# A change to a kernel

A Trainium2 kernel in raw Bass. Each change is traced through the code before it is run; then its result is given, and at the end why.

## The inputs

From the reference program:

~~~python
kernel_name = 'mk_xattn_ffn_d1_seqx_r8_b8fdf1'
~~~

The reference program's inputs, by name, type and shape:

~~~text
x: float32 [64, 64, 128]
ctx_1024: float32 [64, 64, 128]
L0_xattn_Wq: float32 [128, 128]
L0_xattn_bq: float32 [128]
L0_xattn_Wkv: float32 [256, 128]
L0_xattn_bkv: float32 [256]
L0_xattn_q_gamma: float32 [8]
L0_xattn_k_gamma: float32 [8]
L0_ffn_w1: float32 [128, 512]
L0_ffn_b1: float32 [512]
L0_ffn_w2: float32 [512, 128]
L0_ffn_b2: float32 [128]
~~~

## The kernel

This version passes the check below. Parts that the changes do not touch are left out, as marked.

~~~python
from contextlib import ExitStack
import numpy as np
import concourse.bass as bass
from concourse import mybir
F32 = mybir.dt.float32
F16 = mybir.dt.float16
I32 = mybir.dt.int32
I16 = mybir.dt.int16
U16 = mybir.dt.uint16
ALU = mybir.AluOpType
ACT = mybir.ActivationFunctionType
AX = mybir.AxisListType
P = 128
BATCH, SEQ, DIM = 64, 64, 128
TOKENS = BATCH * SEQ
HEADS, DH = 16, 8
FF = 512
TILES = TOKENS // P
STEPS = TILES // 2
PAIRS = HEADS // 2
ROWS = 32
KT = HEADS * ROWS // P
SIDE = 2 * HEADS * ROWS
K_BASE = SIDE + ROWS
VW = 16
VB = 5
GT = 4
GROUPS = TILES // GT
GTOK = GT * P
CH = FF // P
UNITS = 2
UW = CH // UNITS * GTOK
SAFE_SCORE = 60.0
LOWEST_SHIFT = -60000.0
X_POW = 5
Y_LAST = STEPS - 6
X_AT, Y_AT = 4 * HEADS, 4 * HEADS + 2
RC = 4 * HEADS + 4
LN_EPS = 1e-5
RMS_EPS = 1.1920928955078125e-07
FIX = 256.0
ROUND = 12582912.0
SEG = 64
SHIFT = 10
def xattn_ffn(nc, x_d, ctx_d, wq_d, bq_d, wkv_d, bkv_d, gq_d, gk_d, w1_d, b1_d, w2_d, b2_d, out_d):
# ... lines 46 to 49 left out
    w2_v = w2_d.rearrange("(c p) d -> p c d", p=P)
    def runs(n, count):
        return not isinstance(n, int) or 0 <= n < count
    ctx = ExitStack()
    with ctx:
        def sb(name, shape, dt=F32):
            return ctx.enter_context(nc.sbuf_tensor(name, shape, dt))
        def ps(name, shape, dt=F32):
            return ctx.enter_context(nc.psum_tensor(name, shape, dt))
# ... lines 59 to 84 left out
        BR = 96
# ... lines 86 to 107 left out
        def side(buf, which):
            return parts[buf][:, K_BASE * which:K_BASE * which + SIDE]
        def slot(buf, which, n):
            return side(buf, which).rearrange("p (g s d) -> p g s d", s=4, d=DH)[:, :, n, :]
        def both(buf, offset, stride):
            return parts[buf][:, offset:offset + 2 * stride].rearrange("p (w r) -> p w r", w=2)[:, :, 0:SIDE].rearrange(
                "p w (g s d) -> p w g s d", s=4, d=DH)
# ... lines 115 to 118 left out
        def probs_of(s):
            return probs[2 if s == STEPS - 1 else s % 2]
        v_blank = sb("v_blank", [P, 2 * VW])
        v_blk = [sb(f"v_blk{k}", [P, 4, PAIRS, 2, VW]) for k in range(VB)]
# ... lines 123 to 148 left out
        banks_p = ps("banks_p", [P, 2048])
# ... lines 150 to 158 left out
        def bank_s(i):
            return banks_s[i // 2][:, 512 * (i % 2):512 * (i % 2 + 1)]
# ... lines 161 to 177 left out
        S = {n: ctx.enter_context(nc.semaphore(n)) for n in names}
        def wait(eng, name, value):
            if not isinstance(value, int) or value > 0:
                eng.wait_ge(S[name], value)
        def wait_alone(eng, name, value):
            wait(eng, name, value)
            if not isinstance(value, int):
                eng.nop(nofuse=True)
        block = ctx.enter_context(nc.Block())
        SAFE_BITS = int(np.float32((SAFE_SCORE / DH) ** 2).view(np.int32))
        def kvT(c, gg):
            return (bank_qk, bank_o)[c][:, 64 * gg:64 * gg + 64].rearrange("p (i f d) -> p f i d", f=2, d=DH)
        def guarded(eng, tile_stages, before=None):
            eng.wait_ge(S["bound_sq_ready"], 1)
            bits = eng.value_load(bound_sq[0:1, 0:1].bitcast(I32))
            with eng.If(bits > SAFE_BITS):
                if before is not None:
                    before()
                with eng.Fori(0, TILES) as t:
                    tile_stages(t)
                eng.wait_ge(S["g_done"], TILES + 1)
        def segment(u):
            return split[u][:].bitcast(I16).rearrange("p (n w) -> p n w", w=2)[:, :, 1]
        def fraction(u):
            return split[u][:].bitcast(U16).rearrange("p (n w) -> p n w", w=2)[:, :, 0]
        def tok(step_or_group, tile, tiles_per):
            return bass.ds((step_or_group * tiles_per + tile) * P, P)
        @block.sync
        def _(sp):
            def load_x(s):
                wait(sp, f"x_loaded{s % 2}", s // 2 * 16)
                sp.dma_start(x_all[:, bass.ds(s * 2 * P, 2 * P)].rearrange("p (t d) -> p t d", t=2),
                             x_tok[:, bass.ds(s * 2, 2), :]).then_inc(S[f"x_loaded{s % 2}"], 16)
            def load_c(s, par):
                wait(sp, f"c_loaded{par}", s // 2 * 16)
                wait(sp, "c_free", s * 16 if not isinstance(s, int) or s > 1 else 0)
                sp.dma_start(c_in[par][:], c_tok[:, bass.ds(s * 2, 2), :]).then_inc(S[f"c_loaded{par}"], 16)
            load_x(0)
# ... lines 216 to 223 left out
            def guard(t):
                sp.wait_ge(S["g_done"], t + 1)
                sp.dma_start(x_guard[:], x_tok[:, t, :]).then_inc(S["g_loaded"], 16)
                sp.dma_start(c_guard[:], c_tok[:, t, :]).then_inc(S["g_loaded"], 16)
            def turn_parts(s):
                sp.wait_ge(S["hi_ready"], s + 1)
                sp.wait_ge(S["shift_ready"], s + 1)
                sp.wait_ge(S["lo_ready"], s + 1)
                wait(sp, "scores_ready", 4 * (s - 1))
                for which in range(2 if s < STEPS - 1 else 1):
                    sp.dma_start_transpose(partsT[s % 2][:, which, :, :, :].rearrange("p t k n -> p (t k) n"),
                                           side(s % 2, which)).then_inc(S[f"parts_t{s % 2}"], 16)
# ... lines 236 to 240 left out
            for s in range(STEPS):
                if runs(s + 5, STEPS):
                    load_x(s + 5)
                if runs(s + 3, STEPS):
                    load_c(s + 3, (s + 1) % 2)
                if s == 9:
# ... lines 247 to 260 left out
        def _(pool):
# ... lines 262 to 275 left out
            def centre(out, x, mean, n, done):
                return g.tensor_tensor(out[:, :, 0:DIM - 1], x.rearrange("p (t d) -> p t d", t=n)[:, :, 0:DIM - 1],
                                       mean.to_broadcast([P, n, DIM - 1]), ALU.subtract).then_inc(S[done], 1)
            def scale(out, by, n, done):
                return g.tensor_tensor(out[:, :, 0:DIM - 1], out[:, :, 0:DIM - 1],
                                       by.unsqueeze(2).to_broadcast([P, n, DIM - 1]), ALU.mult).then_inc(S[done], 1)
            def centre_x(s):
                wait(pool, "ln_stats", s + 1)
                wait(pool, "in_t", s - 1)
                centre(xn[s % 2][:], x_all[:, s * 2 * P:(s + 1) * 2 * P], stats[(s - 3) % 2][:, 0:2, 1:2], 2, "xn_centred")
# ... lines 286 to 294 left out
            def scale_x(s):
                if s < X_POW:
                    pool.wait_ge(S["x_rstd"], s + 1)
                    by = x_rstd_t[:]
                else:
                    pool.wait_ge(S["rms_ready"], s - 1)
                    by = rms_inv[s % 2][:, X_AT:X_AT + 2]
                pool.wait_ge(S["xn_centred"], s)
                scale(xn[s % 2][:], by, 2, "xn_ready")
            def rate_y(s):
                wait(pool, "ln2_stats", s + 1)
                wait(pool, "y_rstd", s - Y_LAST - 1)
                g.tensor_scalar(var_eps[:, 2:4], stats[s % 2][:, 2:4, 2], 1.0 / DIM, LN_EPS, ALU.mult, ALU.add).then_inc(S["y_var"], 1)
                pool.wait_ge(S["y_var"], s - Y_LAST)
                wait(pool, "xn2_ready", 2 * (s - 1))
                g.tensor_tensor(y_rstd_t[s % 2][:], var_eps[:, 2:4], minus_half[:, 2:4], ALU.pow).then_inc(S["y_rstd"], 1)
            def variances(i):
                first, last = 0, 2
                if runs(i + 5, STEPS):
                    wait(pool, "ln_stats", i + 6)
                else:
                    first = 2
                if runs(i - 2, STEPS):
                    wait(pool, "ln2_stats", i - 1)
                    last = 4
# ... lines 320 to 322 left out
            def shift(s):
                if s == 0:
                    pool.wait_ge(S["parts_zeroed"], 6)
                wait(pool, f"parts_t{s % 2}", 32 * (s // 2))
                g.tensor_copy(slot(s % 2, 0, 3)[:, :, 0].rearrange("p (t k i) -> p t k i", t=2, i=4),
                              minus_max[:, s * 2 * HEADS:(s + 1) * 2 * HEADS].rearrange("p (t i k) -> p t k i", t=2, i=4)).then_inc(S["shift_ready"], 1)
            def lows(s):
                wait(pool, "hi_ready", s + 1)
                wait(pool, f"parts_t{s % 2}", 32 * (s // 2))
                g.tensor_tensor(low_slot[s % 2], qk_hat[:].rearrange("p w t (h d) -> p w (t h) d", d=DH), high_slots[s % 2][:, :, :, 0, :],
                                ALU.subtract).then_inc(S["lo_ready"], 1)
            def residual(s):
                wait(pool, "attn_ready", s + 1)
                xs = x_all[:, bass.ds(s * 2 * P, 2 * P)]
                g.tensor_tensor(xs, xs, attn[:], ALU.add).then_inc(S["x1_ready"], 1)
            def opening(i):
                shift(i + 2)
                lows(i + 2)
                if i < 0:
                    centre_x(i + 5)
                    rate_x(i + 5)
                    scale_x(i + 5)
                else:
                    variances(i)
            def step(i):
                if runs(i - 2, STEPS):
                    residual(i - 2)
                lows(i + 2)
                variances(i)
                if runs(i + 4, STEPS):
                    centre_x(i + 4)
                    scale_x(i + 4)
                if runs(i + 3, STEPS):
                    shift(i + 3)
            rate_x(0)
            g.tensor_copy(ident16[:], ident[:]).then_inc(S["consts_ready"], 1)
            for s in (1, 2):
                centre_x(s)
                rate_x(s)
                scale_x(s)
            def clear_parts():
                g.memset(g_parts[:], 0.0).then_inc(S["g_cleared"], 1)
            def guard(t):
                wait_alone(pool, "g_moments", t + 1)
                g.tensor_scalar(g_var_eps[:], moments[:, :, 1], 1.0, LN_EPS, ALU.mult, ALU.add).then_inc(S["g_var"], 1)
                centre(xn_guard[:], x_guard[:], moments[:, :, 0:1], 1, "g_centred")
                pool.wait_ge(S["g_var"], t + 1)
                g.tensor_tensor(g_rstd[:], g_var_eps[:], minus_half[:, 0:1], ALU.pow).then_inc(S["g_rstd"], 1)
                pool.wait_ge(S["g_centred"], t + 1)
                pool.wait_ge(S["g_rstd"], t + 1)
                scale(xn_guard[:], g_rstd[:], 1, "g_xn")
            guarded(pool, guard, clear_parts)
            for i in range(-2, 1):
                opening(i)
            shift(3)
            for i in range(1, STEPS - 3):
                step(i)
            for s in range(STEPS - 5, STEPS - 3):
                residual(s)
                rate_y(s)
            def f_interpolate(gr, u):
                n = UNITS * gr + u
                wait(pool, "slope_done", n + 1)
                if gr + 1 < GROUPS:
                    wait(pool, "split_ready", n + UNITS + 1)
                else:
                    wait(pool, "actq1_ready", gr)
                g.tensor_tensor(y_raw[u][:], g_lo[n % 3][:], y_raw[u][:], ALU.add).then_inc(S[f"gelu{u}_done"], 1)
            residual(STEPS - 3)
            f_interpolate(0, 0)
            rate_y(STEPS - 3)
            residual(STEPS - 2)
            f_interpolate(0, 1)
            residual(STEPS - 1)
            for gr in range(1, GROUPS - 1):
                f_interpolate(gr, 0)
                if gr <= 2:
                    rate_y(STEPS - 3 + gr)
                f_interpolate(gr, 1)
            f_interpolate(GROUPS - 1, 0)
        @block.scalar
        def _(act):
            a = nc.scalar
            act.dma_start(wkv_raw[:], wkv_v).then_inc(S["wkv_loaded"], 16)
            act.dma_start(wq_raw[:], wq_d).then_inc(S["wq_loaded"], 16)
            for dst, src in ((gq_row[:], gq_d), (gk_row[:], gk_d)):
                act.dma_start(dst, src.unsqueeze(0)).then_inc(S["gammas_loaded"], 16)
            act.dma_start(bkv_row[:], bkv_d.unsqueeze(0)).then_inc(S["bkv_row_loaded"], 16)
            a.preload_act_table_set("natural_log_exp_and_others")
            def blank_v(k):
                if k == 2:
                    act.wait_ge(S["v_template"], 3)
                a.activation(v_blk[k][:].rearrange("p b q h e -> p (b q) (h e)"),
                             v_blank[:].unsqueeze(1).to_broadcast([P, 4 * PAIRS, 2 * VW]), ACT.Copy).then_inc(S["v_blanked"], 1)
            def copy_in(s):
                wait(act, "in_t", s + 1)
                wait(act, "v_proj", s)
                a.activation(xcT[:].rearrange("p a t n -> p (a t n)"), bank_in, ACT.Copy).then_inc(S["in_t_copied"], 1)
            def square(s):
                wait(act, "qk_proj", s + 1)
                wait(act, "ms_ready", s)
                a.activation(qk_sq[:].rearrange("p w t d -> p (w t d)"), bank_qk, ACT.Square).then_inc(S["qk_squared"], 1)
            def rms(s):
                wait(act, "ms_ready", s + 1)
                cols = X_AT if s < 3 else Y_AT if s < 5 else RC
                wait(act, "var_ready", s - 2)
                a.activation(ms_ln[:, 0:cols], ms[:, 0:cols], ACT.Ln, bias=rms_eps[:], scale=1.0 / DH).then_inc(S["ms_logged"], 1)
                wait(act, "ms_logged", s + 1)
                wait(act, "qk_normed", s - 1)
                if s >= X_POW:
                    wait(act, "xn_ready", s)
                wait(act, "xn2_ready", 2 * (s - 6))
                a.activation(rms_inv[s % 2][:, 0:cols], ms_ln[:, 0:cols], ACT.Exp, scale=-0.5).then_inc(S["rms_ready"], 1)
            def copy_outT(s):
                wait(act, "pv_done", s + 1)
                wait(act, "out_back", s)
                a.activation(outT[:].rearrange("p t g n -> p (t g n)"), bank_o, ACT.Copy).then_inc(S["outT_copied"], 1)
            def exps(s, i):
                wait(act, "scores_ready", 4 * s + i + 1)
                if s < STEPS - 1:
                    wait(act, "pv_done", s - 1)
                a.activation(probs_of(s)[i][:].rearrange("p t g n -> p (t g n)"), bank_s(i), ACT.Exp).then_inc(S["probs_ready"], 1)
            def step(i):
                if runs(i - 1, STEPS):
                    exps(i - 1, 0)
                    exps(i - 1, 1)
                if runs(i + 2, STEPS):
                    copy_in(i + 2)
                if runs(i - 1, STEPS):
                    exps(i - 1, 2)
                if runs(i - 2, STEPS):
                    copy_outT(i - 2)
                if runs(i - 1, STEPS):
                    exps(i - 1, 3)
                if runs(i + 2, STEPS):
                    square(i + 2)
                if runs(i + 2, STEPS):
                    rms(i + 2)
            blank_v(2)
            act.wait_ge(S["wkv_transposed"], 1)
            for gg in range(2):
                a.activation(wvT[:, :, :, gg, :], kvT(1, gg), ACT.Copy).then_inc(S["w_ready_act"], 1)
            def guard(t):
                act.wait_ge(S["g_in_t"], t + 1)
                a.activation(g_xcT[:].rearrange("p a n -> p (a n)"), g_in, ACT.Copy).then_inc(S["g_in_copied"], 1)
                act.wait_ge(S["g_qk"], t + 1)
                a.activation(g_sq[:, 0, :], g_q, ACT.Square).then_inc(S["g_squared"], 1)
                a.activation(g_sq[:, 1, :], g_qk[:, DIM:2 * DIM], ACT.Square).then_inc(S["g_squared"], 1)
                act.wait_ge(S["g_ms"], t + 1)
                a.activation(g_ms_ln[:], g_ms[:], ACT.Ln, bias=rms_eps[:], scale=1.0 / DH).then_inc(S["g_logged"], 1)
                act.wait_ge(S["g_logged"], t + 1)
                a.activation(g_rms_inv[:], g_ms_ln[:], ACT.Exp, scale=-0.5).then_inc(S["g_rms"], 1)
                act.wait_ge(S["g_parts_t"], t + 1)
                a.activation(g_partsT[:].rearrange("p w k n -> p w (k n)"), bank_turn.rearrange("p (w r) -> p w r", w=2), ACT.Copy).then_inc(S["g_parts_copied"], 1)
            act.wait_ge(S["setup_dve"], 5)
            copy_in(0)
            act.wait_ge(S["bkv_spread"], 1)
            kv = bkv_rep.rearrange("p (h d e) -> p h d e", d=DH, e=2)
            for gg in range(2):
                at = B_K + 64 * gg
                a.activation(b_rows[:, at:at + 64].rearrange("p (f i d) -> p f i d", f=2, d=DH),
                             kv[0:BR, 8 * gg:8 * gg + 8, :, 0].rearrange("p (i f) d -> p f i d", f=2), ACT.Copy).then_inc(S["bk_ready"], 1)
            for half in range(2):
                rows = slice(64 * half, 64 * half + 64)
                for gg in range(2):
                    a.activation(bv_rep[rows, :, gg, :], kv[rows, 8 * gg + half:8 * gg + 8:2, :, 1], ACT.Copy).then_inc(S["bv_ready"], 1)
            guarded(act, guard)
            square(0)
            rms(0)
            copy_in(1)
            blank_v(3)
            square(1)
            rms(1)
            copy_in(2)
            blank_v(4)
            square(2)
            rms(2)
            for i in range(1, STEPS - 2):
                step(i)
            def copy_x2(gr):
                wait(act, "x2_t", gr + 1)
                wait(act, "h_proj", UNITS * (gr - 1))
                a.activation(x2T[gr % 2][:], bank_in, ACT.Copy, scale=FIX).then_inc(S["x2_t_copied"], 1)
            def round_hidden(gr, u):
                n = UNITS * gr + u
                wait(act, "h_proj", n + 1)
                wait(act, "split_ready", n - 1)
                a.activation(hz[u][:], banks_s[u][:], ACT.Identity, bias=round_c[:]).then_inc(S["hz_ready"], 1)
            def gelu_low(gr, u):
                n = UNITS * gr + u
                wait(act, "split_ready", n + 1)
                if n >= 3:
                    wait(act, f"gelu{(n - 3) % 2}_done", (n - 3) // 2 + 1)
                a.activation(g_lo[n % 3][:], segment(u), ACT.Gelu, bias=gelu_low_at[:], scale=SEG / FIX).then_inc(S["glo_ready"], 1)
            def gelu_high(gr, u):
                n = UNITS * gr + u
                wait(act, "slope_done", n)
                if n == 0:
                    act.wait_ge(S["hz_first"], 1)
                a.activation(g_hi, segment(u), ACT.Gelu, bias=gelu_high_at[:], scale=SEG / FIX).then_inc(S["ghi_ready"], 1)
            def round_out_ff(gr):
                wait(act, "ff_proj", gr + 1)
                a.activation(bank_o, bank_o, ACT.Identity, bias=round_out[:]).then_inc(S["ffr_ready"], 1)
            def unit(stage, n):
                if n < UNITS * GROUPS:
                    stage(n // UNITS, n % UNITS)
            def group(gr):
                n = UNITS * gr
                unit(gelu_high, n + 1)
                if gr == 0:
                    copy_x2(2)
                unit(gelu_low, n + 2)
                if gr == 0:
                    copy_outT(STEPS - 2)
                if gr >= 1:
                    round_out_ff(gr - 1)
                unit(round_hidden, n + 3)
                unit(gelu_high, n + 2)
                if gr == 0:
                    copy_outT(STEPS - 1)
                unit(gelu_low, n + 3)
                unit(round_hidden, n + 4)
                if gr + 3 < GROUPS:
                    copy_x2(gr + 3)
            for i in range(2):
                exps(STEPS - 3, i)
            copy_x2(0)
            for i in range(2, 4):
                exps(STEPS - 3, i)
            act.wait_ge(S["k_turned"], 1)
            act.wait_ge(S["scores_ready"], 4 * (STEPS - 2))
            a.activation(partsT[1][:, 1, :, :, :].rearrange("p t k n -> p (t k n)"), bank_turn_k, ACT.Copy).then_inc(S["k_copied"], 1)
            for i in range(2):
                exps(STEPS - 2, i)
            copy_outT(STEPS - 4)
            for i in range(2, 4):
                exps(STEPS - 2, i)
            for i in range(4):
                exps(STEPS - 1, i)
            a.preload_act_table(ACT.Gelu)
            gelu_low(0, 0)
            gelu_high(0, 0)
            copy_outT(STEPS - 3)
            gelu_low(0, 1)
            round_hidden(1, 0)
            for gr in range(GROUPS):
                group(gr)
            for half in range(2):
                act.wait_ge(S["tail_proj"], half + 1)
                y = banks_s[0][:, GTOK * half:GTOK * half + 2 * DIM]
                a.activation(y, y, ACT.Identity, bias=round_out[:]).then_inc(S["tail_rounded"], 1)
        @block.vector
        def _(dve):
            v = nc.vector
            v.memset(warm_in[:], 1.0).then_inc(S["warm_set"], 1)
            for dst, value in ((rms_eps, RMS_EPS), (round_c, ROUND), (round_out, ROUND / FIX),
                               (gelu_low_at, 0.0), (gelu_high_at, SEG / FIX)):
                v.memset(dst[:], value).then_inc(S["setup_dve"], 1)
            v.memset(one_row[:], 1.0).then_inc(S["one_set"], 1)
            for ones in (xn[0][:, :, DIM - 1], xn[1][:, :, DIM - 1], xn_guard[:, :, DIM - 1], xn2_all[:].rearrange("p (t d) -> p t d", d=DIM)[:, :, DIM - 1]):
                v.memset(ones, 1.0).then_inc(S["setup_dve"], 1)
            v.memset(v_blank[:], 0.0).then_inc(S["v_template"], 1)
            for buf in range(2):
                for which in range(2):
                    v.memset(slot(buf, which, 3), 0.0).then_inc(S["parts_zeroed"], 1)
            v.memset(pick16[:], 0.0).then_inc(S["pick_set"], 1)
            v.memset(b_parts[:], 0.0).then_inc(S["b_zeroed"], 1)
            dve.wait_ge(S["v_template"], 1)
            for half in range(2):
# ... lines 592 to 600 left out
            def by_token(s):
                return x_all[:, bass.ds(s * 2 * P, 2 * P)].rearrange("p (t d) -> p d t", t=2)
            def ln_statistics(s):
                wait(dve, f"x_loaded{s % 2}", (s // 2 + 1) * 16)
                wait(dve, "xn_centred", s - 2)
                if s - 2 < X_POW:
                    wait(dve, "x_rstd", s - 1)
                else:
                    wait(dve, "var_ready", s - 1 - X_POW)
                v.bn_stats(stats[(s - 3) % 2][:, 0:2, :].rearrange("p t e -> p (t e)"), by_token(s)).then_inc(S["ln_stats"], 1)
            def ln2_statistics(s):
                wait(dve, "x1_ready", s + 1)
                wait(dve, "xn2_ready", 2 * (s - 1))
                v.bn_stats(stats[s % 2][:, 2:4, :].rearrange("p t e -> p (t e)"), by_token(s)).then_inc(S["ln2_stats"], 1)
            def norm_x2(s):
                if s <= Y_LAST:
                    wait(dve, "rms_ready", s + 6)
                    rs = rms_inv[(s + 5) % 2][:, Y_AT:RC]
                else:
                    wait(dve, "y_rstd", s - Y_LAST)
                    rs = y_rstd_t[s % 2]
# ... lines 622 to 625 left out
            def mean_square(s):
                wait(dve, "qk_squared", s + 1)
                wait(dve, "ms_logged", s)
                v.tensor_reduce(ms[:, 0:4 * HEADS], qk_sq[:].rearrange("p w t (h d) -> p (w t h) d", d=DH), AX.X, ALU.add).then_inc(S["ms_ready"], 1)
            def normalise(s):
                wait(dve, "rms_ready", s + 1)
                wait(dve, "v_proj", s + 1)
                wait(dve, "lo_ready", s)
                wait(dve, "hi_ready", s)
                v.tensor_tensor(qk_hat[:].rearrange("p w t (h d) -> p w (t h) d", d=DH),
                                qg_k.rearrange("p w (e d) -> p w e d", d=DH),
                                rms_inv[s % 2][:, 0:4 * HEADS].rearrange("p (w e) -> p w e", w=2).unsqueeze(3).to_broadcast([P, 2, 2 * HEADS, DH]), ALU.mult).then_inc(S["qk_normed"], 1)
            def highs(s):
                wait(dve, "qk_normed", s + 1)
                wait(dve, f"parts_t{s % 2}", 32 * (s // 2))
                hat = qk_hat[:].rearrange("p w t (h d) -> p w (t h) d", d=DH)
                v.tensor_copy(high_slots[s % 2], hat.unsqueeze(3).to_broadcast([P, 2, 2 * HEADS, 2, DH])).then_inc(S["hi_ready"], 1)
            def bias_v(s):
# ... lines 644 to 647 left out
                if s < 2:
                    dve.wait_ge(S["v_ones"], 2)
                else:
                    wait(dve, "v_blanked", min(s - 1, VB - 2))
                for half in range(2):
# ... lines 653 to 657 left out
            def heads_out(s):
                wait(dve, "out_back", s + 1)
                wait(dve, "x1_ready", s)
                o = bank_o.rearrange("p (c e) -> p c e", e=VW)
                v.reciprocal(den_inv[:], o[:, :, DH]).then_inc(S["den_ready"], 1)
                wait(dve, "den_ready", s + 1)
                v.tensor_tensor(attn[:].rearrange("p (c d) -> p c d", d=DH), o[:, :, 0:DH],
                                den_inv[:].unsqueeze(2).to_broadcast([P, 2 * HEADS, DH]), ALU.mult).then_inc(S["attn_ready"], 1)
            def step(i):
                mean_square(i + 2)
                if runs(i + 5, STEPS):
                    ln_statistics(i + 5)
                if runs(i - 2, STEPS):
                    heads_out(i - 2)
                normalise(i + 2)
                highs(i + 2)
                bias_v(i + 2)
                if runs(i - 2, STEPS):
                    ln2_statistics(i - 2)
                if runs(i - 3, STEPS):
                    norm_x2(i - 3)
            ln_statistics(0)
# ... lines 680 to 708 left out
            def setup(instruction, then=True):
                nonlocal done
                instruction.then_inc(S["setup_dve"], 1)
                done += 1
                if then:
                    dve.wait_ge(S["setup_dve"], done)
            def bias_parts(cols, stage, ready):
# ... lines 716 to 721 left out
                elif stage == 3:
                    setup(v.tensor_tensor(b_rest[0:32, cols], b_rest[0:32, cols], b_parts[0:32, cols], ALU.subtract))
                else:
                    v.tensor_copy(b_parts[0:32, cols], b_rest[0:32, cols]).then_inc(S[ready], 1)
            ln_statistics(1)
            ln_statistics(2)
            def guard(t):
                dve.wait_ge(S["g_loaded"], 2 * 16 * t + 32)
                v.bn_stats(stats_guard[:], x_guard[:]).then_inc(S["g_stats"], 1)
                wait_alone(dve, "g_stats", t + 1)
                v.bn_aggr(moments[:, 0, :], stats_guard[:]).then_inc(S["g_moments"], 1)
                dve.wait_ge(S["g_squared"], 2 * t + 2)
                v.tensor_reduce(g_ms[:], g_sq[:].rearrange("p q (h d) -> p (q h) d", d=DH), AX.X, ALU.add).then_inc(S["g_ms"], 1)
                dve.wait_ge(S["g_rms"], t + 1)
                v.tensor_tensor(g_hat[:].rearrange("p t (h d) -> p (t h) d", d=DH), g_qk.rearrange("p (e d) -> p e d", d=DH),
                                g_rms_inv[:].unsqueeze(2).to_broadcast([P, 2 * HEADS, DH]), ALU.mult).then_inc(S["g_normed"], 1)
                dve.wait_ge(S["g_normed"], t + 1)
                dve.wait_ge(S["g_cleared"], 1)
                for which in range(2):
                    v.tensor_copy(g_parts[:, which, :].rearrange("p (g s d) -> p g s d", s=4, d=DH)[:, :, 1, :],
                                  g_hat[:, which, :].rearrange("p (h d) -> p h d", d=DH)).then_inc(S["g_high"], 1)
                dve.wait_ge(S["g_scores"], t + 1)
                for j in range(2):
                    v.tensor_reduce(row_max[:, 2 * j:2 * j + 2, :],
                                    banks_s[j][:].rearrange("p (i k n) -> p i k n", i=2, n=64)[:, :, 0:KT, :],
                                    AX.X, ALU.max).then_inc(S["g_max"], 1)
                dve.wait_ge(S["g_max"], 2 * t + 2)
                v.tensor_scalar(minus_max[:, bass.ds(t * HEADS, HEADS)], row_max[:].rearrange("p i k -> p (i k)"),
                                -1.0, LOWEST_SHIFT, ALU.mult, ALU.max).then_inc(S["g_done"], 1)
            guarded(dve, guard)
            def split_biases(stage):
                bias_parts(slice(0, B_END), stage, "b_ready")
# ... lines 754 to 791 left out
            def round_first(u):
                dve.wait_ge(S["h_proj"], u + 1)
                v.tensor_scalar(hz[u][:], (g_hi, banks_s[1][:])[u], ROUND, None, ALU.add).then_inc(S["hz_first"], 1)
            def f_split(gr, u):
                n = UNITS * gr + u
                dve.wait_ge(S["hz_first"], min(n + 1, UNITS))
                wait(dve, "hz_ready", n + 1 - UNITS)
                wait(dve, "ghi_ready", n - 1)
                wait(dve, "glo_ready", n - 1)
                wait(dve, "slope_done", n - 1)
                v.tensor_scalar(split[u][:], hz[u][:].bitcast(I32), SHIFT, None, ALU.logical_shift_left).then_inc(S["split_ready"], 1)
            def f_rise(gr, u):
                n = UNITS * gr + u
                wait(dve, "ghi_ready", n + 1)
                wait(dve, "glo_ready", n + 1)
                v.tensor_tensor(g_hi, g_hi, g_lo[n % 3][:], ALU.subtract).then_inc(S["rise_ready"], 1)
            def f_slope(gr, u):
                n = UNITS * gr + u
                wait(dve, "rise_ready", n + 1)
                wait(dve, "split_ready", n + 1)
                wait(dve, f"actq{u}_ready", gr)
                v.scalar_tensor_tensor(y_raw[u][:], g_hi, 1.0 / (SEG << SHIFT), fraction(u), ALU.mult, ALU.mult).then_inc(S["slope_done"], 1)
            def f_round(gr, u):
                wait(dve, f"gelu{u}_done", gr + 1)
                wait(dve, ("actq0_used", "ff_proj")[u], gr)
                v.tensor_scalar(act_q[u][:].rearrange("p c n -> p (c n)"), y_raw[u][:], ROUND / FIX, ROUND / FIX, ALU.add, ALU.subtract).then_inc(S[f"actq{u}_ready"], 1)
            def f_out(gr):
                wait(dve, "ffr_ready", gr + 1)
                xs = x_all[:, gr * GTOK:(gr + 1) * GTOK]
                v.scalar_tensor_tensor(xs, bank_o, ROUND / FIX, xs, ALU.subtract, ALU.add).then_inc(S["y_ready"], 1)
# ... lines 822 to 827 left out
                    heads_out(STEPS - 3)
                if gr >= 1:
                    f_round(gr - 1, 1)
                if 1 <= gr <= 3:
                    norm_x2(STEPS - 4 + gr)
                if gr + 1 < GROUPS:
                    f_split(gr + 1, 0)
                f_rise(gr, 1)
                f_slope(gr, 1)
                if gr <= 2:
                    ln2_statistics(STEPS - 3 + gr)
                if gr == 0:
                    heads_out(STEPS - 2)
                if 1 <= gr < GROUPS - 1:
                    f_out(gr - 1)
                f_round(gr, 0)
                if gr + 1 < GROUPS:
                    f_split(gr + 1, 1)
            heads_out(STEPS - 4)
            round_first(0)
            f_split(0, 0)
            ln2_statistics(STEPS - 4)
            norm_x2(STEPS - 5)
            dve.wait_ge(S["x2_t"], 2)
            v.tensor_scalar(x2T[1][:], bank_in, FIX, None, ALU.mult).then_inc(S["x2_t_copied"], 1)
            norm_x2(STEPS - 4)
            round_first(1)
            f_split(0, 1)
            for gr in range(GROUPS):
                group(gr)
            last = GROUPS - 1
            lo = g_lo[(UNITS * GROUPS - 1) % 3]
            dve.wait_ge(S["slope_done"], UNITS * GROUPS)
            dve.wait_ge(S["ff_proj"], last)
            for c in range(2):
                cols = slice(GTOK * c, GTOK * c + GTOK)
                v.tensor_tensor(y_raw[1][:, cols], lo[:, cols], y_raw[1][:, cols], ALU.add).then_inc(S["tail_sum"], 1)
            for c in range(2):
                dve.wait_ge(S["tail_sum"], c + 1)
                v.tensor_scalar(act_q[1][:, c, :], y_raw[1][:, GTOK * c:GTOK * c + GTOK], ROUND / FIX, ROUND / FIX,
                                ALU.add, ALU.subtract).then_inc(S["tail_act"], 1)
            f_out(last - 1)
            for half in range(2):
                dve.wait_ge(S["tail_rounded"], half + 1)
                xs = x_all[:, last * GTOK + 2 * DIM * half:last * GTOK + 2 * DIM * half + 2 * DIM]
                v.scalar_tensor_tensor(xs, banks_s[0][:, GTOK * half:GTOK * half + 2 * DIM], ROUND / FIX, xs,
                                       ALU.subtract, ALU.add).then_inc(S["tail_ready"], 1)
        @block.tensor
        def _(pe):
            t_ = nc.tensor
            pe.wait_ge(S["warm_set"], 1)
            def warm(widths):
                for n in widths:
                    t_.matmul(bank_s(2)[:, 0:n * P], warm_in[:], warm_in[:].unsqueeze(1).to_broadcast([P, n, P]), start=True, stop=True)
            warm((4, 3))
            pe.wait_ge(S["identity_ready"], 1)
            pe.wait_ge(S["wkv_loaded"], 16)
            for c in range(2):
                last = t_.transpose((bank_qk, bank_o)[c][:, 0:DIM], wkv_raw[:, c, :], ident[:])
            last.then_inc(S["wkv_transposed"], 1)
            pe.wait_ge(S["one_set"], 1)
            pe.wait_ge(S["gqk_ready"], 1)
            t_.matmul(gqk, one_row[:], gqk_row[:], start=True, stop=True).then_inc(S["gqk_spread"], 1)
            pe.wait_ge(S["bkv_row_loaded"], 16)
            t_.matmul(bkv_rep, one_row[:], bkv_row[:], start=True, stop=True).then_inc(S["bkv_spread"], 1)
            pe.wait_ge(S["wq_centred"], 1)
            pe.wait_ge(S["bq_loaded"], 16)
            t_.transpose(bank_x[:, 0:DIM], wq_c[:], ident[:]).then_inc(S["wq_transposed"], 1)
            def bias(bank, b0, width, times):
                t_.matmul(bank.rearrange("p (t d) -> p t d", t=times), pick16[:],
                          b_parts[:, b0:b0 + width].unsqueeze(1).to_broadcast([P, times, width]), start=True, stop=False)
            def transpose_in(s):
                wait(pe, f"c_loaded{s % 2}", (s // 2 + 1) * 16)
                wait(pe, "in_t_copied", s)
                for t in range(2):
                    last = t_.transpose(bank_in[:, P * (2 + t):P * (3 + t)], c_in[s % 2][:, t, :], ident[:])
                last.then_inc(S["c_free"], 32 if s == 0 else 16)
                if s == 0:
                    pe.wait_ge(S["xn_first"], 2)
                else:
                    wait(pe, "xn_ready", s)
                for t in range(2):
                    last = t_.transpose(bank_in[:, P * t:P * t + P], xn[s % 2][:, t, :], ident[:])
                last.then_inc(S["in_t"], 1)
            def early_bias():
                pe.wait_ge(S["one_set"], 1)
                pe.wait_ge(S["bk_row_ready"], 2)
                t_.matmul(bank_qk[:, 2 * DIM:4 * DIM].rearrange("p (t d) -> p t d", t=2), one_row[:],
                          bk_row[:].unsqueeze(1).to_broadcast([1, 2, DIM]), start=True, stop=False)
            def project(s):
                wait(pe, "qk_normed", s)
                if s == 0:
                    pe.wait_ge(S["w_ready"], 2)
                    pe.wait_ge(S["w_ready_act"], 2)
                if s == 1:
                    pe.wait_ge(S["b_ready"], 1)
                if s < 1:
                    early_bias()
                else:
                    bias(bank_qk[:, 2 * DIM:4 * DIM], B_K, DIM, 2)
                wait(pe, "in_t_copied", s + 1)
                for t in range(2):
                    t_.matmul(bank_qk[:, DIM * (2 + t):DIM * (3 + t)], xcT[:, 1, t, :], wkT[:].rearrange("p h d -> p (h d)"),
                              start=False, stop=(t == 1))
                if s == 0:
                    pe.wait_ge(S["wq_ready"], 2)
                for t in range(2):
                    last = t_.matmul(bank_qk[:, DIM * t:DIM * (t + 1)], xcT[:, 0, t, :], wqT[:], start=True, stop=True)
                last.then_inc(S["qk_proj"], 1)
                if s == 0:
                    pe.wait_ge(S["wqg_ready"], 1)
                wait(pe, "v_evac", 2 * s)
                for t in range(2):
                    t_.matmul(bank_x[:, DIM * (2 + t):DIM * (3 + t)], xcT[:, 0, t, :], wqgT[:], start=True, stop=True)
                for b in range(4):
                    for half in range(2):
                        w = wvT[:, half, :, :, :].rearrange("p i g d -> p (i g d)")
                        last = t_.matmul(bank_x[64 * half:64 * half + 64, 64 * b:64 * b + 64],
                                         xcT[:, 1, b // 2, 64 * (b % 2):64 * (b % 2) + 64], w, start=True, stop=True)
                last.then_inc(S["v_proj"], 1)
            def scores_bank(s, t, i):
                if t == 0:
                    wait(pe, "probs_ready", 4 * s + i - 3)
                rg = slice(ROWS * i, ROWS * i + ROWS)
                for k in range(KT):
                    half, gg = k % 2, k // 2
                    for b in range(2):
                        cols, c0 = slice(64 * b, 64 * b + 64), (2 * t + gg) * P + 64 * b
                        last = t_.matmul(bank_s(i)[64 * half:64 * half + 64, c0:c0 + 64],
                                         partsT[s % 2][rg, 1, t, k, cols], partsT[s % 2][rg, 0, t, k, cols],
                                         start=True, stop=True, tile_position=(ROWS * i, 64 * half))
                if t == 1:
                    last.then_inc(S["scores_ready"], 1)
            def scores(s, t):
                if t == 0:
                    wait(pe, f"parts_t{s % 2}", 32 * (s // 2 + 1))
                for i in range(4):
                    scores_bank(s, t, i)
            def scores_last():
                s = STEPS - 1
                pe.wait_ge(S[f"parts_t{s % 2}"], 32 * (s // 2) + 16)
                pe.wait_ge(S["k_copied"], 1)
                for i in range(4):
                    for t in range(2):
                        scores_bank(s, t, i)
            def times_v(s, t):
                if t == 0:
                    wait(pe, "probs_ready", 4 * s + 4)
                    wait(pe, "v_evac", 2 * s + 2)
                    wait(pe, "attn_ready", s)
                    if s == 0:
                        pe.wait_ge(S["ffn_ready"], 1)
                for gg in range(2):
                    for b in range(2):
                        for i in range(4):
                            c0 = (2 * t + gg) * P + 64 * b
                            last = t_.matmul(bank_o[ROWS * i:ROWS * i + ROWS, c0:c0 + 64],
                                             v_blk[s % VB][:, 2 * t + b, 2 * i + gg, :, :].rearrange("p h e -> p (h e)"),
                                             probs_of(s)[i][:, t, gg, 64 * b:64 * b + 64],
                                             start=True, stop=True, tile_position=(0, ROWS * i))
                if t == 1:
                    last.then_inc(S["pv_done"], 1)
            def out_back(s):
                wait(pe, "outT_copied", s + 1)
                for a in range(4):
                    last = t_.transpose(bank_o[:, P * a:P * a + P], outT[:, a // 2, a % 2, :], ident[:])
                last.then_inc(S["out_back"], 1)
            def step(i):
                for t in range(2):
                    if runs(i - 1, STEPS):
                        scores(i - 1, t)
                if runs(i + 2, STEPS):
                    transpose_in(i + 2)
                for t in range(2):
                    if runs(i - 2, STEPS):
                        times_v(i - 2, t)
                if runs(i + 2, STEPS):
                    project(i + 2)
                if runs(i - 2, STEPS):
                    out_back(i - 2)
            def guard(t):
                pe.wait_ge(S["g_xn"], t + 1)
                t_.transpose(g_in[:, 0:P], xn_guard[:, 0, :], ident[:])
                t_.transpose(g_in[:, P:2 * P], c_guard[:], ident[:]).then_inc(S["g_in_t"], 1)
                pe.wait_ge(S["g_in_copied"], t + 1)
                t_.matmul(g_q, g_xcT[:, 0, :], wqT[:], start=True, stop=True)
                t_.matmul(g_qk[:, 0:DIM], g_xcT[:, 0, :], wqgT[:], start=True, stop=True)
                t_.matmul(g_qk[:, DIM:2 * DIM], one_row[:], bk_row[:], start=True, stop=False)
                t_.matmul(g_qk[:, DIM:2 * DIM], g_xcT[:, 1, :], wkT[:].rearrange("p h d -> p (h d)"), start=False, stop=True).then_inc(S["g_qk"], 1)
                pe.wait_ge(S["g_high"], 2 * t + 2)
                for which in range(2):
                    for k in range(KT):
                        c0 = (which * KT + k) * P
                        last = t_.transpose(bank_turn[:, c0:c0 + P], g_parts[:, which, P * k:P * k + P], ident16[:])
                last.then_inc(S["g_parts_t"], 1)
                pe.wait_ge(S["g_parts_copied"], t + 1)
                for i in range(4):
                    rg = slice(ROWS * i, ROWS * i + ROWS)
                    for k in range(KT):
                        for b in range(2):
                            cols = slice(64 * b, 64 * b + 64)
                            last = t_.matmul(bank_s(i)[cols, 64 * k:64 * k + 64], g_partsT[rg, 0, k, cols], g_partsT[rg, 1, k, cols],
                                             start=True, stop=True, tile_position=(ROWS * i, 64 * b))
                last.then_inc(S["g_scores"], 1)
            transpose_in(0)
            project(0)
            transpose_in(1)
            pe.wait_ge(S["consts_ready"], 4)
            pe.wait_ge(S["bk_ready"], 2)
            pe.wait_ge(S["bv_ready"], 4)
            guarded(pe, guard)
            def spread_w1_row(half):
                cols = slice(256 * half, 256 * half + 256)
                t_.matmul(bank_o[:, cols], one_row[:], w1_row[:, cols], start=True, stop=True).then_inc(S["w1_row_spread"], 1)
            pe.wait_ge(S["w1_row_loaded"], 16)
            spread_w1_row(0)
            project(1)
            transpose_in(2)
            spread_w1_row(1)
            project(2)
            for i in range(1, STEPS - 2):
                step(i)
            def transpose_x2(gr):
                wait(pe, "xn2_ready", 4 * (gr + 1))
                if gr == 0:
                    pe.wait_ge(S["in_t_copied"], STEPS)
                if gr == 1:
                    pe.wait_ge(S["k_copied"], 1)
                wait(pe, "x2_t_copied", gr)
                for t in range(GT):
                    last = t_.transpose(bank_in[:, P * t:P * t + P], xn2_all[:, (GT * gr + t) * P:(GT * gr + t + 1) * P], ident[:])
                last.then_inc(S["x2_t"], 1)
            def hidden(gr, u):
                n = UNITS * gr + u
                wait(pe, "x2_t_copied", gr + 1)
                if n < 3:
                    pe.wait_ge(S["probs_ready"], 4 * STEPS)
                if n == 3:
                    pe.wait_ge(S["hz_first"], 2)
                wait(pe, "hz_ready", n - 1 - UNITS)
                for c in range(CH // UNITS):
                    f0 = P * (CH // UNITS * u + c)
                    last = t_.matmul(banks_s[u][:, GTOK * c:GTOK * (c + 1)], w1[:, f0:f0 + P], x2T[gr % 2][:], start=True, stop=True)
                last.then_inc(S["h_proj"], 1)
            def down(gr, u):
                if u == 0:
                    if gr == 0:
                        pe.wait_ge(S["attn_ready"], STEPS)
                        pe.wait_ge(S["w2_loaded"], 16)
                    wait(pe, "y_ready", gr)
                wait(pe, f"actq{u}_ready", gr + 1)
                if u == 0:
                    bias(bank_o, B_2, DIM, GT)
                for t in range(GT):
                    out = bank_o[:, DIM * t:DIM * t + DIM]
                    for c in range(CH // UNITS):
                        last = t_.matmul(out, act_q[u][:, c, P * t:P * t + P], w2[:, CH // UNITS * u + c, :],
                                         start=False, stop=(u == UNITS - 1 and t == GT - 1 and c == CH // UNITS - 1))
                last.then_inc(S[("actq0_used", "ff_proj")[u]], 1)
            def group(gr):
                if gr >= 1:
                    down(gr - 1, 1)
                if gr + 2 < GROUPS:
                    hidden(gr + 2, 0)
                if gr == 0:
                    out_back(STEPS - 2)
                    pv(STEPS - 1)
                if gr + 3 < GROUPS:
                    transpose_x2(gr + 3)
                if gr == 0:
                    out_back(STEPS - 1)
                down(gr, 0)
                if gr + 2 < GROUPS:
                    hidden(gr + 2, 1)
            def hidden_first(c):
                f0 = P * c
                return t_.matmul((bank_x, bank_qk)[c], w1[:, f0:f0 + P], x2T[0][:], start=True, stop=True)
            def pv(s):
                for t in range(2):
                    times_v(s, t)
            for t in range(2):
                scores(STEPS - 3, t)
            transpose_x2(0)
            pe.wait_ge(S["b1_loaded"], 16)
            pe.wait_ge(S["qk_normed"], STEPS)
            pe.wait_ge(S["x2_t_copied"], 1)
            pe.wait_ge(S["lo_ready"], STEPS)
            for c in range(2 * KT):
                last = t_.transpose(bank_turn_k[:, P * c:P * c + P], side(1, 1)[:, P * c:P * c + P], ident16[:])
            last.then_inc(S["k_turned"], 1)
            for t in range(2):
                scores(STEPS - 2, t)
            pv(STEPS - 4)
            hidden_first(1)
            out_back(STEPS - 4)
            scores_last()
            pe.wait_ge(S["v_evac"], 2 * STEPS)
            hidden_first(0).then_inc(S["h_proj"], 1)
            transpose_x2(1)
            hidden(0, 1)
            pv(STEPS - 3)
            hidden(1, 0)
            out_back(STEPS - 3)
            hidden(1, 1)
            transpose_x2(2)
            pv(STEPS - 2)
            for gr in range(GROUPS - 1):
                group(gr)
            down(GROUPS - 2, 1)
            last = GROUPS - 1
            pe.wait_ge(S["hz_ready"], UNITS * (GROUPS - 1))
            for half in range(2):
                bias(banks_s[0][:, GTOK * half:GTOK * half + 2 * DIM], B_2, DIM, 2)
            def out_tile(t):
                c0 = GTOK * (t // 2) + DIM * (t % 2)
                return banks_s[0][:, c0:c0 + DIM]
            pe.wait_ge(S["actq0_ready"], GROUPS)
            for t in range(GT):
                for c in range(2):
                    t_.matmul(out_tile(t), act_q[0][:, c, P * t:P * t + P], w2[:, c, :], start=False, stop=False)
            for c in range(2):
                pe.wait_ge(S["tail_act"], c + 1)
                for t in range(GT):
                    product = t_.matmul(out_tile(t), act_q[1][:, c, P * t:P * t + P], w2[:, 2 + c, :],
                                        start=False, stop=(c == 1 and t % 2 == 1))
                    if c == 1 and t % 2 == 1:
                        product.then_inc(S["tail_proj"], 1)
_INS = ['x', 'ctx_1024', 'L0_xattn_Wq', 'L0_xattn_bq', 'L0_xattn_Wkv', 'L0_xattn_bkv', 'L0_xattn_q_gamma',
        'L0_xattn_k_gamma', 'L0_ffn_w1', 'L0_ffn_b1', 'L0_ffn_w2', 'L0_ffn_b2']
_OUTS = [((BATCH, SEQ, DIM), 'float32')]
def kernel(**inputs):
    import numpy as _np
    import concourse.bacc as _bacc
    from concourse import mybir as _mybir
    from concourse.bass_utils import run_bass_kernel_spmd as _run
    nc = _bacc.Bacc("TRN2", target_bir_lowering=False, num_devices=1)
    arrays, args = {}, []
    for name in _INS:
        a = _np.ascontiguousarray(inputs[name])
        arrays[f"in_{name}_dram"] = a
        args.append(nc.dram_tensor(f"in_{name}_dram", a.shape, _mybir.dt.from_np(a.dtype), kind="ExternalInput").ap())
    for i, (shape, dtype) in enumerate(_OUTS):
        dt = _mybir.dt.from_np(_np.dtype(dtype))
        args.append(nc.dram_tensor(f"out_{i}_dram", shape, dt, kind="ExternalOutput").ap())
    xattn_ffn(nc, *args)
    r = _run(nc, [arrays], core_ids=[0])
    return _np.asarray(r.results[0]["out_0_dram"])
~~~

## The check

Each version is built for the chip and then run in the instruction-level simulator with its race detector on. The run must end, and the outputs must be finite and agree with the reference within bounds. A version can fail by a data race, a semaphore race, a deadlock, NaN or inf, wrong values, a read of memory that it has not written, or a refusal by the build. The simulator fills memory that was never written with NaN and refuses most reads of bytes that still belong to an earlier tile.

## Change 1, to the kernel above

~~~diff
--- before.py
+++ after.py
@@ -443,21 +443,19 @@
                     wait(act, "pv_done", s - 1)
                 a.activation(probs_of(s)[i][:].rearrange("p t g n -> p (t g n)"), bank_s(i), ACT.Exp).then_inc(S["probs_ready"], 1)
             def step(i):
-                if runs(i - 1, STEPS):
+                if i > 1:
                     exps(i - 1, 0)
-                    exps(i - 1, 1)
-                if runs(i + 2, STEPS):
-                    copy_in(i + 2)
-                if runs(i - 1, STEPS):
-                    exps(i - 1, 2)
+                    rms(i + 1)
+                else:
+                    rms(i + 1)
+                    exps(i - 1, 0)
+                exps(i - 1, 1)
+                exps(i - 1, 2)
+                copy_in(i + 2)
+                exps(i - 1, 3)
                 if runs(i - 2, STEPS):
                     copy_outT(i - 2)
-                if runs(i - 1, STEPS):
-                    exps(i - 1, 3)
-                if runs(i + 2, STEPS):
-                    square(i + 2)
-                if runs(i + 2, STEPS):
-                    rms(i + 2)
+                square(i + 2)
             blank_v(2)
             act.wait_ge(S["wkv_transposed"], 1)
             for gg in range(2):
@@ -496,9 +494,9 @@
             copy_in(2)
             blank_v(4)
             square(2)
-            rms(2)
             for i in range(1, STEPS - 2):
                 step(i)
+            rms(STEPS - 1)
             def copy_x2(gr):
                 wait(act, "x2_t", gr + 1)
                 wait(act, "h_proj", UNITS * (gr - 1))
@@ -914,7 +912,7 @@
                 pe.wait_ge(S["bk_row_ready"], 2)
                 t_.matmul(bank_qk[:, 2 * DIM:4 * DIM].rearrange("p (t d) -> p t d", t=2), one_row[:],
                           bk_row[:].unsqueeze(1).to_broadcast([1, 2, DIM]), start=True, stop=False)
-            def project(s):
+            def project_qk(s):
                 wait(pe, "qk_normed", s)
                 if s == 0:
                     pe.wait_ge(S["w_ready"], 2)
@@ -934,6 +932,7 @@
                 for t in range(2):
                     last = t_.matmul(bank_qk[:, DIM * t:DIM * (t + 1)], xcT[:, 0, t, :], wqT[:], start=True, stop=True)
                 last.then_inc(S["qk_proj"], 1)
+            def project_gv(s):
                 if s == 0:
                     pe.wait_ge(S["wqg_ready"], 1)
                 wait(pe, "v_evac", 2 * s)
@@ -945,6 +944,9 @@
                         last = t_.matmul(bank_x[64 * half:64 * half + 64, 64 * b:64 * b + 64],
                                          xcT[:, 1, b // 2, 64 * (b % 2):64 * (b % 2) + 64], w, start=True, stop=True)
                 last.then_inc(S["v_proj"], 1)
+            def project(s):
+                project_qk(s)
+                project_gv(s)
             def scores_bank(s, t, i):
                 if t == 0:
                     wait(pe, "probs_ready", 4 * s + i - 3)
@@ -993,16 +995,17 @@
                     last = t_.transpose(bank_o[:, P * a:P * a + P], outT[:, a // 2, a % 2, :], ident[:])
                 last.then_inc(S["out_back"], 1)
             def step(i):
+                if i == 1:
+                    project_gv(i + 1)
                 for t in range(2):
-                    if runs(i - 1, STEPS):
-                        scores(i - 1, t)
-                if runs(i + 2, STEPS):
-                    transpose_in(i + 2)
+                    scores(i - 1, t)
+                if i > 1:
+                    project_gv(i + 1)
+                transpose_in(i + 2)
                 for t in range(2):
                     if runs(i - 2, STEPS):
                         times_v(i - 2, t)
-                if runs(i + 2, STEPS):
-                    project(i + 2)
+                project_qk(i + 2)
                 if runs(i - 2, STEPS):
                     out_back(i - 2)
             def guard(t):
@@ -1044,7 +1047,7 @@
             project(1)
             transpose_in(2)
             spread_w1_row(1)
-            project(2)
+            project_qk(2)
             for i in range(1, STEPS - 2):
                 step(i)
             def transpose_x2(gr):
@@ -1105,6 +1108,7 @@
             def pv(s):
                 for t in range(2):
                     times_v(s, t)
+            project_gv(STEPS - 1)
             for t in range(2):
                 scores(STEPS - 3, t)
             transpose_x2(0)
~~~

### Trace

1. Hunks in diff order.
- ACT `step(i)`: order becomes `exps(i-1,0)`, `rms(i+1)` (swapped at i=1), `exps` 1 and 2, `copy_in(i+2)`, `exps` 3, `copy_outT(i-2)`, `square(i+2)`. It touches `ms_ln`, `rms_inv`, `xcT`, `outT`, `qk_sq`, `probs`.
- ACT around the loop: `rms(2)` leaves the prologue and `rms(STEPS - 1)` follows the loop.
- PE `project` splits into `project_qk` (`bank_qk`, `qk_proj`) and `project_gv` (`bank_x`, `v_proj`).
- PE `step(i)`: `project_gv(i+1)` runs before the scores at i=1 and after them otherwise; `project_qk(i+2)` keeps its place.
- PE prologue: `project_qk(2)` only. PE tail: `project_gv(STEPS - 1)` before `scores(STEPS - 3)`.

2. Coverage and dropped guards. STEPS = 16, so both loops run i = 1..13. ACT has `rms` 0 and 1 before, 2..14 inside and 15 after. PE has gv 0 and 1 through `project`, 2..14 inside and 15 after; qk has 0, 1, 2, then 3..15. Each runs once in order, so counts equal s+1. The dropped `runs` tests were true: i-1 is 0..12 and i+2 is 3..15.

3. Does `xcT` survive until the delayed gv reads it? `copy_in(s)` has `wait(act, "v_proj", s)`. For i=1, `copy_in(3)` needs v_proj 3, from `project_gv(2)`. For i=7, `copy_in(9)` needs 9, from gv(8). For i=13, `copy_in(15)` needs 15, from gv(14). These stand earlier on PE in the same step. gv(15) reads the last contents, after `project_qk(15)` waited `in_t_copied` 16. The buffer is held by that wait.

4. Can `copy_in` cycle with PE? `copy_in(i+2)` needs in_t i+3 from `transpose_in(i+2)`, after gv(i+1). That transpose waits `in_t_copied` i+2, made in the previous ACT step. gv(i+1) waits v_evac 2(i+1), which needs `bias_v(i)` after `normalise(i)`. `normalise(i)` uses rms_ready i+1 and v_proj i+1, from the previous step. No edge points forward.

5. Does `bank_x` get overwritten while DVE reads it? gv(s) follows `project_qk(s)`, which waited `qk_normed` s, so `normalise(s-1)` is complete; gv also waits v_evac 2s for the V half. `bias_v` is partly left out, but DVE passes `normalise(s)`'s v_proj s+1 before it. A matmul on the other side of the bank at the same time is thus excluded. Moving gv later does not weaken either wait.

6. Does `bank_qk` remain safe now that `qk_proj` and `v_proj` are far apart? `square(s)` reads after qk_proj s+1. `normalise(s)` reads after rms_ready s+1, which follows `ms_ready` and hence `square(s)`, so ACT and DVE reads do not meet. `project_qk(s+1)` waits qk_normed s+1. Accumulation: `bias` starts K and the K products use `start=False`, all finished before Q's `start=True`; the Trainium skill (PSUM — Partial Sum Buffer) states that this flag clears only bits over the bank, and that TensorE matmuls complete in program order. gv writes another bank, so it cannot interrupt the group.

7. Does delayed `rms` form a cycle? At i=1, `rms(2)` needs ms_ready 3 from square(2) and `mean_square(2)`; `normalise(2)` then needs v_proj 3, which gv(2) gives ahead of scores(0). At i=2, `exps(1,0)` needs scores(1), whose parts come from highs(1), shift(1) and lows(1). Generally `exps(i-1,0)` needs `turn_parts(i-1)`, based on rms(i-1) and gv(i-1), both in step i-2. `project_qk(i+2)` waits qk_normed i+2, needing rms(i+1) and gv(i+1), both already ahead in step i. `square(i+2)` follows that. The cross-engine cycle is open.

8. Pool's part: `rms(s)` waits var_ready s-2, given by `variances(s-3)`. For rms(3), that is `opening(0)`, after lows(2), which needs hi_ready 3 and rms(2) in ACT step 1. For s=5, xn_ready 5 comes from `scale_x(5)` in Pool step 1, waiting rms_ready 4 from rms(3) in ACT step 2; rms(5) is ACT step 4. For s=15, xn_ready 15 is Pool step 11 and needs rms(13). `xn2_ready` 18 for s=15 is `norm_x2(8)`, DVE step 11. All precede their use.

9. Are `ms`, `ms_ln` and `rms_inv` overwritten early? `mean_square(s)` waits ms_logged s. `variances` is partly left out, but in Pool order it follows lows(i+2), and hi_ready i+3 implies that rms(i+2)'s Ln has read `ms`. For `ms_ln`, Ln(s) is reached after square(s), whose qk_proj s+1 needs qk_normed s, hence rms_ready s: the old Exp has finished reading. `rms_inv[s % 2]` keeps its waits for qk_normed s-1, xn_ready s and xn2_ready 2(s-6).

10. Does `copy_outT` after `exps(i-1,3)` deadlock? It waits pv_done i-1, from `times_v(i-2)`, whose probabilities were made in ACT step i-1. PE then passes `project_qk(i+2)`, needing in_t_copied i+3, issued before `copy_outT` on ACT, and reaches `out_back(i-2)`. In the next step, `scores(i)` needs `exps(i-1)`, already done. Pool residual and DVE `heads_out(i-2)` wait on that out_back; DVE first runs `mean_square(i+2)`, which needs square(i+2), itself waiting only on qk_proj and earlier work. No loop.

11. `v_blk[s % 5]` rewrite: hidden lines may wait, but v_proj s+1 now comes from PE step s-1, after times_v(s-5) in step s-3. The reader is even farther behind. `probs` reuse retains pv_done s-1, met by PE step s-1 before ACT step s+1.

12. Tail. gv(15) needs v_evac 30 from bias_v(14), after rms(14) and gv(14) of step 13. rms(15) needs square(15) and mean_square(15), then normalise(15) gets v_proj 16 from gv(15), ahead of PE's `wait_ge(S["qk_normed"], STEPS)`. `exps(13,0)` follows rms(15), while scores(13) follows gv(15); rms(15) and gv(15) do not block each other. `hidden_first(0)` still waits v_evac 32, and `hidden_first(1)` follows qk_normed 16, so both reused banks are free.

13. Guard path and prologue: `guarded` stands before `project(1)` and before square(0), unchanged. `spread_w1_row(1)` remains ahead of `project_qk(2)`, and DVE's left-out prologue can receive v_proj 3 without any step-1 score.

14. The riskiest new access is gv(i+1) reading `xcT` and writing `bank_x` one step late; `wait(act, "v_proj", s)` closes the read, and the qk_normed and v_evac waits close the write. No fault was found in the printed lines; the forecast is a pass, with small doubt for omitted prologue code.

Verdict before the run: it passes the check (chance of passing: 90 in 100).

### Result

The version passed the check. It also gave the right result on a Trainium2 chip.

## Why change 1 passed

A near version failed with a data race:

~~~text
PsumBankConflict: PSUM bank conflict (core 0): DVE READ(banks_p) and the earlier PE WRITE(banks_p) both use PSUM bank 1, partitions 0-31, and nothing orders them: the earlier instruction is PE instruction #1579 and engine DVE is only synchronized with PE instructions through #1577.
Prior Instruction I-4046 :  PE Matmult out=[dt.float32@banks_p_set+896:[[2048, 128], [1, 128]]] in=[dt.float32@wqgT_set:[[128, 128], [1, 128]], dt.float32@xcT_set+128:[[512, 128], [1, 128]]] start_tensor_calc=True stop_tensor_calc=True tile_size=(128, 128) tile_position=(0, 0) 
[cut]
~~~

From that version to this one:

~~~diff
--- before.py
+++ after.py
@@ -1110,5 +1110,4 @@
                     times_v(s, t)
             project_gv(STEPS - 1)
-            project_gv(STEPS - 1)
             for t in range(2):
                 scores(STEPS - 3, t)
~~~

The weak place is the V and G projection, which now runs one step late into `bank_x` while DVE still reads that bank in `normalise` and `bias_v`. The code decides it by pairing one write with one release. `project_gv(s)` is issued after `project_qk(s)`, whose `wait(pe, "qk_normed", s)` puts `normalise(s-1)` behind it. Its own `wait(pe, "v_evac", 2 * s)` does the same for `bias_v(s-1)`. DVE then reads only after `wait(dve, "v_proj", s + 1)`, met by the last matmul of that single call.

The near version calls `project_gv(STEPS - 1)` twice. The first call raises `v_proj` to 16 and frees DVE. The second asks only for `v_evac` 30, already met, so it writes again while nothing holds the DVE reads. The message shows this: the PE write reads `wqgT` and `xcT_set+128` and lands at `banks_p_set+896`, which fits the t=1 matmul of `project_gv` in bank 1. It is #1579, while DVE is ordered only through #1577, likely the last matmul of the first call. The DVE reader is not named; `normalise(15)` is likely. The PSUM page of the Trainium skill says two engines on one bank and quadrant at once raise a collision on silicon. The near version on a chip: not run.

The trace in hindsight. Steps 2 and 5 decided it: each `project_gv` runs once, and `qk_normed` and `v_evac` order its write behind the earlier reads, while `v_proj` orders the new reads behind it. Step 11 is false where it says pv_done s-1 is "met by PE step s-1": that count comes from `times_v(s-2)`, which runs in PE step s. The wait in `exps` still holds, so the conclusion stands. Step 5 leaned partly on the left-out body of `bias_v`, step 9 partly on `variances`, step 8 on the end of `norm_x2`, and step 13 on DVE's left-out prologue. The passing run settles for the simulator that these gave no deadlock or race, and the chip run gave the right result.

To carry over. When a projection is split off and moved later, check that each write of its PSUM bank happens once per release: the waits before it must cover the previous reads, and the counted increment the consumer waits for must not come from before its last write.
